# A change to a kernel

A Trainium2 kernel in Tile. Each change is traced through the code before it is run; then its result is given, and at the end why.

## The inputs

The reference program's inputs, by name, type and shape:

~~~text
x: float32 [1, 384, 192, 192]
L0_conv_w_qkv: float32 [1152, 384]
L0_conv_b_qkv: float32 [1152]
L0_conv_w_dw: float32 [1152, 1, 3, 3]
L0_conv_b_dw: float32 [1152]
L0_conv_w_proj: float32 [384, 384]
L0_conv_b_proj: float32 [384]
L0_conv_temperature: float32 [8, 1, 1]
L0_conv_a1: float32 [1]
L0_conv_a2: float32 [1]
L0_conv_a3: float32 [1]
L0_conv_a4: float32 [1]
L1_conv_w0: float32 [384, 1, 13, 13]
L1_conv_w1: float32 [384, 1, 5, 5]
L1_conv_w2: float32 [384, 1, 7, 7]
L1_conv_w3: float32 [384, 1, 5, 5]
L1_conv_w4: float32 [384, 1, 3, 3]
L1_conv_w5: float32 [384, 1, 3, 3]
L1_conv_w6: float32 [384, 1, 3, 3]
L1_conv_bn0: float32 [4, 384]
L1_conv_bn1: float32 [4, 384]
L1_conv_bn2: float32 [4, 384]
L1_conv_bn3: float32 [4, 384]
L1_conv_bn4: float32 [4, 384]
L1_conv_bn5: float32 [4, 384]
L1_conv_bn6: float32 [4, 384]
~~~

## The kernel

This version passes the check below. Parts that the changes do not touch are left out, as marked.

~~~python
from contextlib import ExitStack
import concourse.bass as bass
import concourse.tile as tile
from concourse import mybir
from concourse._compat import with_exitstack
F32 = mybir.dt.float32
AF = mybir.ActivationFunctionType
ALU = mybir.AluOpType
AX = mybir.AxisListType
PSUM = bass.MemoryType.PSUM
DRAM = bass.MemoryType.DRAM
P = 128
C = 384
NJ = C // P
H = W = 192
HW = H * W
HS = WS = 96
NG = 32
HEADS = 8
CH = C // HEADS
NPR = HEADS // 2
KEEP = (CH // 2, CH * 2 // 3, CH * 3 // 4, CH * 4 // 5)
BRANCHES = ((5, 1), (7, 1), (5, 2), (3, 3), (3, 4), (3, 5))
K0 = 13
PAD = K0 // 2
NS = 112
UQ = 4
MR = H // UQ
BR, BC = 8, 16
NT, NBQ = H // BR, W // BC
# ... lines 31 to 34 left out
ME = MR // NE
TE = NT // NE
WP = W + 16
ZS = 24 * BC
AV_BLOCKS = [
# ... lines 40 to 50 left out
def tile_attn_then_large_kernel_conv(ctx: ExitStack, tc: tile.TileContext, a: dict, out: bass.AP):
    nc = tc.nc
    x = a["x"]
    const = ctx.enter_context(tc.tile_pool(name="const", bufs=1))
    dram = ctx.enter_context(tc.tile_pool(name="dram", bufs=1, space=DRAM))
    sums = dram.tile([C, HS * WS], F32, name="sums")
    pds = [dram.tile([2, P, HS // 2 * WS], F32, name=f"pd{j}") for j in range(NJ)]
    zds = [dram.tile([P, UQ * 32, ZS], F32, name=f"zd{j}") for j in range(NJ)]
    KX = BC - 1 + K0 + 32 - K0
    wfd = dram.tile([C, KX * K0], F32, name="wfd")
    ident = const.tile([P, P], F32, name="ident")
# ... lines 62 to 67 left out
    def rsqrt(pool, v, eps, name, least=None):
        shape = list(v.shape)
        ve = pool.tile(shape, F32, name=f"{name}_ve")
        if least is None:
            nc.vector.tensor_scalar(ve, v, eps, None, ALU.add)
        else:
            nc.vector.tensor_scalar(ve, v, least, None, ALU.max)
        sd = pool.tile(shape, F32, name=f"{name}_sd")
        nc.scalar.activation(sd, ve, AF.Sqrt)
        r = pool.tile(shape, F32, name=f"{name}_r")
        nc.vector.reciprocal(r, sd)
        t = pool.tile(shape, F32, name=f"{name}_t")
        nc.vector.tensor_mul(t, r, r)
        nc.vector.tensor_mul(t, t, ve)
        nc.vector.tensor_scalar(t, t, -0.5, 1.5, ALU.mult, ALU.add)
        nc.vector.tensor_mul(r, r, t)
        return r
    def group_stats(pool, psum, mv, name):
        ps = psum.tile([NG, 1], F32, tag="gs", name=f"{name}_ps")
# ... lines 87 to 92 left out
        pb = psum.tile([P, NJ, 1], F32, tag="gs", name=f"{name}_pb")
# ... lines 94 to 101 left out
        pv = psum.tile([NG, 1], F32, tag="gs", name=f"{name}_pv")
# ... lines 103 to 107 left out
        sb = pool.tile([NG, 2], F32, name=f"{name}_sb")
# ... lines 109 to 112 left out
        pc = psum.tile([P, NJ, 2], F32, tag="gs", name=f"{name}_pc")
# ... lines 114 to 122 left out
    gn0 = const.tile([P, NJ, 2], F32, name="gn0")
    mv0 = const.tile([P, NJ, 2], F32, name="mv0")
    with (
        tc.tile_pool(name="s1", bufs=1) as s1,
        tc.tile_pool(name="sx", bufs=4) as sx,
        tc.tile_pool(name="s_ps", bufs=2, space=PSUM) as s_ps,
    ):
        stats = s1.tile([P, NJ, HW // 512, 6], F32, name="stats")
        FB = 4608
        for j in range(NJ):
            for b in range(HW // FB):
                xt = sx.tile([P, FB], F32, name=f"xs_{j}_{b}", tag="xs")
# ... lines 135 to 142 left out
        scale = rsqrt(s1, bn[:, :, 3, :], 1e-5, "bn")
        nc.vector.tensor_mul(scale, scale, bn[:, :, 0, :])
        sh = s1.tile([P, NJ, 7], F32, name="sh")
        nc.vector.tensor_mul(sh, bn[:, :, 2, :], scale)
        nc.vector.tensor_sub(sh, bn[:, :, 1, :], sh)
        nc.vector.tensor_reduce(shift, sh, AX.X, ALU.add)
        wf = s1.tile([P, NJ, KX, K0], F32, name="wf")
        nc.gpsimd.memset(wf, 0.0)
        wbs = []
        for i, (k, _) in enumerate(((K0, 1),) + BRANCHES):
# ... lines 153 to 156 left out
            wbs.append(wb)
        c0 = BC - 1
        for j in range(NJ):
            nc.vector.tensor_scalar(wf[:, j, c0 : c0 + K0, :], wbs[0][:, j], scale[:, j, 0:1], None, ALU.mult)
            for i, (k, r) in enumerate(BRANCHES):
                o = PAD - r * (k - 1) // 2
                n = r * (k - 1) + 1
                zv = wf[:, j, c0 + o : c0 + o + n : r, o : o + n : r]
                nc.vector.scalar_tensor_tensor(zv, wbs[i + 1][:, j], scale[:, j, i + 1 : i + 2], zv, ALU.mult, ALU.add)
        nc.gpsimd.dma_start(
            out=wfd.rearrange("(j p) s -> p j s", p=P), in_=wf.rearrange("p j x y -> p j (x y)")
        )
        for j in range(NJ):
            nc.vector.bn_aggr(mv0[:, j, :], stats[:, j].rearrange("p n s -> p (n s)"))
        nc.vector.tensor_copy(gn0, in_one(group_stats(s1, s_ps, mv0, "g0")))
    mv1 = const.tile([P, NJ, 2], F32, name="mv1")
# ... lines 173 to 515 stand in the diff
            tc.tile_pool(name="b1_ps", bufs=2, space=PSUM) as b1_ps,
        ):
            nc.sync.dma_start(out=bpj, in_=a["b_proj"])
            stats = b1.tile([P, NJ, NBB, 6], F32, name="stats_s")
            def load_sums(b):
                sm = bx.tile([P, NJ, NBK], F32, tag="sm", name=f"sm_{b}")
                nc.sync.dma_start(
                    out=sm, in_=sums[:, b * NBK : (b + 1) * NBK].rearrange("(j p) n -> p j n", p=P)
                )
                return sm
            with tc.manual_schedule():
                sms = [load_sums(b) for b in range(2)]
                for b in range(NBB):
                    if b + 2 < NBB:
                        sms.append(load_sums(b + 2))
                    pss = []
                    for i in range(NJ):
                        ps = b1_ps.tile([P, NBK], F32, tag=f"av{i}", name="av")
                        js = AV_BLOCKS[i]
                        for j in js:
                            nc.tensor.matmul(
                                ps,
                                lhsT=bd[:, j, i * P : (i + 1) * P],
                                rhs=v[:, j, b * RB : (b + 1) * RB, :].rearrange("p r w -> p (r w)"),
                                start=(j == js[0]),
                                stop=(j == js[-1]),
                            )
                        pss.append(ps)
# ... lines 544 to 547 left out
                    sm = sms.pop(0)
# ... lines 549 to 554 left out
            nc.vector.reciprocal(t, gn0[:, :, 0])
            nc.vector.tensor_scalar(quarter, t, 0.25, None, ALU.mult)
            nc.vector.tensor_mul(t, t, gn0[:, :, 1])
            nc.vector.tensor_sub(pre[:, :, 0], bpj, t)
            nc.vector.tensor_mul(t, mvs[:, :, 1], quarter)
            nc.vector.tensor_mul(t, t, quarter)
# ... lines 561 to 567 stand in the diff
        l1a = ctx_l1.enter_context(tc.tile_pool(name="l1a", bufs=1, side="right"))
        d1 = ctx_l1.enter_context(tc.tile_pool(name="d1", bufs=1, side="right"))
        d_ps = ctx_l1.enter_context(tc.tile_pool(name="d_ps", bufs=1, space=PSUM))
        l_ps = ctx_l1.enter_context(tc.tile_pool(name="l_ps", bufs=4, space=PSUM))
        par = l1.tile([P, KK, NJ, 2], F32, name="par")
        edge = l1.tile([P, 2, KK, NJ, 2], F32, name="edge")
        cb = l1.tile([P, C], F32, name="cb")
        xn, xp = [], []
        def patches(pool, i):
            t = pool.tile([P, ME + 1, WP], F32, name=f"xn{i}")
            nc.gpsimd.memset(t, 0.0)
            xn.append(t)
            t = pool.tile([P, CC, NQ, NBQ], F32, name=f"xp{i}")
            nc.gpsimd.memset(t, 0.0)
            xp.append(t)
        patches(l1, 0)
        mask = l1.tile([P, UQ, BC], F32, name="mask")
        nc.vector.tensor_copy(mask, ident.rearrange("p (u c) -> p u c", u=UQ)[:, :, PAD : PAD + BC])
        sdb = l1.tile([P, C], F32, name="sdb")
        inside = d1.tile([P, 2], F32, name="inside")
        nc.vector.tensor_reduce(inside[:, 0:1], ident.rearrange("p (a e) -> p e a", e=NE)[:, 1:NE], AX.XY, ALU.add)
# ... lines 589 to 591 left out
        idv = ident.rearrange("p (k c) -> p k c", c=CC)
        def derive(i, stats):
# ... lines 594 to 596 left out
            yield
            yield
# ... lines 599 to 607 left out
            js = range(max(0, i - 1), i + 1)
            for j in js:
# ... lines 610 to 614 left out
                ps = d_ps.tile([P, 2, P], F32, tag="gs", name=f"shp{j}")
# ... lines 616 to 632 left out
                        pp = d_ps.tile([P, KK, NJ * 2], F32, tag="gs", name="pp")
# ... lines 634 to 647 left out
        raws, ups, taps = {}, {}, {}
# ... lines 649 to 652 left out
        def load_rows(k):
# ... lines 654 to 659 left out
            j, kk = divmod(k, KK)
            pd = pds[j]
            for u in range(UQ):
                o = x.offset + k * CC * HW + (u - 2) * W
                rows = ME * UQ * W
# ... lines 665 to 686 left out
        def load_taps(k):
            wt = taps[k] = rotate("wt", k, [P, CC, ZS], 3)
            j, kk = divmod(k, KK)
# ... lines 690 to 701 left out
        def normalize1(k, i):
            j, kk = divmod(k, KK)
            raw, t = raws[k], xn[k % 2]
            m0, m1, pr = ((1, ME, par), (0, 1, edge[:, 0]), (ME, ME + 1, edge[:, 1]))[i]
            nc.scalar.activation(
# ... lines 707 to 709 left out
                bias=pr[:, kk, j, 1:2],
                scale=pr[:, kk, j, 0:1],
            )
        def arrange(k, n=ME):
            t, d = xn[k % 2], xp[k % 2]
            for s0, n in [(ME, 1)] + [(g, n) for g in range(0, ME, n)]:
                row = t[:, s0, :]
                at = d[:, :, 1 + s0, :]
# ... lines 718 to 726 left out
        def convolve(k, c, co):
            wt, d = taps[k], xp[k % 2]
            ps = l_ps.tile([P, NT, NBQ], F32, tag="conv", name="conv")
            for g in range(NGR):
                o = (NGR - 1 - g) * UQ * BC
                nc.tensor.matmul(
                    ps,
# ... lines 734 to 739 left out
            nc.scalar.activation(co[:, c], ps, AF.Identity, bias=cb[:, cc : cc + 1])
        def finish(k, co, lo):
            o = lo.tile([P, TE, 2, W], F32, tag="o", name=f"o_{k}")
            at, of = o[:, 0], co[:, :, 0, :]
            nc.vector.transpose(
                bass.AP(at.tensor, at.offset, [list(at.ap[0]), [2 * W, TE], [BC, NBQ], [W, 2], [1, BC]]),
                bass.AP(
                    of.tensor,
                    of.offset,
                    [list(of.ap[0]), [NBQ, TE], [1, NBQ], [NT * NBQ, CC], [TE * NBQ, NE]],
                ),
            )
            for u in range(UQ):
                nc.gpsimd.dma_start(
                    out=bass.AP(
                        out.tensor,
                        out.offset + k * CC * HW + 2 * u * W,
                        [[ME * UQ * W, CC * NE], [BR * W, TE], [1, 2 * W]],
                    ),
                    in_=o[u * 32 : (u + 1) * 32].rearrange("p t y w -> p t (y w)"),
                )
        running = []
        def advance():
            for g in list(running):
# ... lines 764 to 775 stand in the diff
                def load_sum(n):
                    i, b = divmod(n, NBB)
                    smj[n] = by.tile([P, NBK], F32, tag="smj", name=f"smj_{n}", bufs=5)
                    nc.sync.dma_start(out=smj[n], in_=sums[i * P : (i + 1) * P, b * NBK : (b + 1) * NBK])
                for n in range(4):
                    load_sum(n)
                for n in range(NJ * NBB):
                    i, b = divmod(n, NBB)
                    if n + 4 < NJ * NBB:
                        load_sum(n + 4)
                    if b == 0 and i > 0:
                        running.append(derive(i - 1, stats1))
                    advance()
                    ps = b2_ps.tile([P, NBK], F32, tag="pj", name="pj")
                    for j in range(NJ):
                        nc.tensor.matmul(
                            ps,
                            lhsT=wp[:, j, i * P : (i + 1) * P],
# ... lines 794 to 797 left out
                    pj = by.tile([P, 2, RB // 2, WS], F32, tag="pjs", name="pjs")
                    nc.scalar.activation(
                        pj.rearrange("p y r w -> p r y w"),
                        ps.rearrange("p (r y w) -> p r y w", y=2, w=WS),
                        AF.Identity,
                        bias=bpj[:, i : i + 1],
# ... lines 804 to 832 left out
    with (
        tc.tile_pool(name="l2", bufs=1) as l2,
        tc.tile_pool(name="more", bufs=1) as more,
        tc.tile_pool(name="lo", bufs=2) as lo,
    ):
        pools["more"] = more
        with tc.manual_schedule():
# ... lines 840 to 846 left out
            last = None
            for k in range(NK):
# ... lines 849 to 867 left out
                last = co
# ... lines 869 to 897 left out
    rows = np.zeros((NG, 2, NS), f)
# ... lines 899 to 911 left out
~~~

## The check

Each version is built for the chip and then run in the instruction-level simulator with its race detector on. The run must end, and the outputs must be finite and agree with the reference within bounds. A version can fail by a data race, a semaphore race, a deadlock, NaN or inf, wrong values, a read of memory that it has not written, or a refusal by the build. The simulator fills memory that was never written with NaN and refuses most reads of bytes that still belong to an earlier tile. Tile gives a tile its slot at its first write; tiles of one tag take their slots in the order in which the code first writes them, while other ready work may be reordered; a deadlock over slots is found when the kernel is built.

## Change 1, to the kernel above

~~~diff
--- before.py
+++ after.py
@@ -173,343 +173,403 @@
     pre = const.tile([P, NJ, 2], F32, name="pre")
     bpj = const.tile([P, NJ], F32, name="bpj")
     quarter = const.tile([P, NJ], F32, name="quarter")
-    ctx_z, ctx_bd, ctx_l1 = ExitStack(), ExitStack(), ExitStack()
+    ctx_bd, ctx_l1 = ExitStack(), ExitStack()
     with ExitStack() as ctx_v:
         vpool = ctx_v.enter_context(tc.tile_pool(name="vpool", bufs=1))
         NM = 3 * NJ
         R = 4
         NB = HS // R
         SR = 2
+        P2 = 2 * CH
+        NEG = -(2.0**127)
         v = vpool.tile([P, NJ, HS, WS], F32, name="v")
         ssq = vpool.tile([P, 2 * NJ, NB], F32, name="ssq")
-        with tc.tile_pool(name="gram", bufs=1, space=PSUM) as gps:
-            gram = gps.tile([2 * CH, NPR, 2 * CH], F32, name="gram")
-            with (
-                tc.tile_pool(name="a2", bufs=1) as a2,
-                tc.tile_pool(name="ax", bufs=4) as ax,
-                tc.tile_pool(name="aw", bufs=1) as aw,
-                tc.tile_pool(name="qkvps", bufs=2, space=PSUM) as qkvps,
-                tc.tile_pool(name="trps", bufs=2, space=PSUM) as trps,
-                tc.tile_pool(name="jps", bufs=1, space=PSUM) as jps,
-            ):
-                wq = a2.tile([P, NJ, 3 * C], F32, name="wq")
-                nc.sync.dma_start(out=wq, in_=a["wqkvT"].rearrange("(j p) o -> p j o", p=P))
-                bq = a2.tile([P, NM], F32, name="bq")
-                nc.scalar.dma_start(out=bq, in_=a["b_qkv"])
-                wd = a2.tile([P, NM, 9], F32, name="wd")
-                nc.scalar.dma_start(out=wd, in_=a["w_dw"].rearrange("(m p) t -> p m t", p=P))
-                bdw = a2.tile([P, NM], F32, name="bdw")
-                nc.scalar.dma_start(out=bdw, in_=a["b_dw"])
-                gap = a2.tile([P, 7 * BC], F32, name="gap")
-                nc.gpsimd.memset(gap, 0.0)
-                def clear(n):
-                    j, n = divmod(n, 2 * UQ)
-                    u, below = divmod(n, 2)
-                    o, k = ((4 + u + K0) * BC, 7 - u) if below else (0, 4 + u)
-                    zd = zds[j]
-                    nc.gpsimd.dma_start(
-                        out=bass.AP(
-                            zd.tensor, zd.offset + u * 32 * ZS + o, [[UQ * 32 * ZS, P], [ZS, 32], [1, k * BC]]
-                        ),
-                        in_=gap[:, : k * BC].unsqueeze(1).to_broadcast([P, 32, k * BC]),
+        ctx_a, ctx_qk = ExitStack(), ExitStack()
+        gps = ctx_a.enter_context(tc.tile_pool(name="gram", bufs=1, space=PSUM))
+        gram = gps.tile([2 * CH, NPR, 2 * CH], F32, name="gram")
+        a2 = ctx_a.enter_context(tc.tile_pool(name="a2", bufs=1))
+        ax = ctx_a.enter_context(tc.tile_pool(name="ax", bufs=4))
+        aw = ctx_a.enter_context(tc.tile_pool(name="aw", bufs=1))
+        qkvps = ctx_a.enter_context(tc.tile_pool(name="qkvps", bufs=2, space=PSUM))
+        a1 = ctx_qk.enter_context(tc.tile_pool(name="a1", bufs=1))
+        trps = ctx_qk.enter_context(tc.tile_pool(name="trps", bufs=2, space=PSUM))
+        jps = ctx_qk.enter_context(tc.tile_pool(name="jps", bufs=1, space=PSUM))
+        wqk = a1.tile([P, NJ, 2 * C], F32, name="wqk")
+        wv = a2.tile([P, NJ, C], F32, name="wv")
+        wqkv = a["wqkvT"].rearrange("(j p) o -> p j o", p=P)
+        nc.sync.dma_start(out=wqk, in_=wqkv[:, :, : 2 * C])
+        nc.sync.dma_start(out=wv, in_=wqkv[:, :, 2 * C :])
+        bq = a2.tile([P, NM], F32, name="bq")
+        nc.scalar.dma_start(out=bq, in_=a["b_qkv"])
+        wd = a2.tile([P, NM, 9], F32, name="wd")
+        nc.scalar.dma_start(out=wd, in_=a["w_dw"].rearrange("(m p) t -> p m t", p=P))
+        bdw = a2.tile([P, NM], F32, name="bdw")
+        nc.scalar.dma_start(out=bdw, in_=a["b_dw"])
+        gap = a2.tile([P, 7 * BC], F32, name="gap")
+        nc.gpsimd.memset(gap, 0.0)
+        def clear(n):
+            j, n = divmod(n, 2 * UQ)
+            u, below = divmod(n, 2)
+            o, k = ((4 + u + K0) * BC, 7 - u) if below else (0, 4 + u)
+            zd = zds[j]
+            nc.gpsimd.dma_start(
+                out=bass.AP(
+                    zd.tensor, zd.offset + u * 32 * ZS + o, [[UQ * 32 * ZS, P], [ZS, 32], [1, k * BC]]
+                ),
+                in_=gap[:, : k * BC].unsqueeze(1).to_broadcast([P, 32, k * BC]),
+            )
+        pool_t = []
+        for m in range(NM):
+            pt = (a1 if m < 2 * NJ else a2).tile([P, R + 2, WS + 2], F32, name=f"pooled{m}")
+            nc.gpsimd.memset(pt, 0.0)
+            pool_t.append(pt)
+        def rows(b):
+            k0 = 1 if b == 0 else 0
+            return k0, R - k0, R - k0 + (1 if b == NB - 1 else 0)
+        xts, accs = {}, {}
+        def load(B, sb):
+            row0 = (B % NB * R + sb * SR) * 2
+            xt = ax.tile([P, NJ, 2 * SR * W], F32, tag="xt", name=f"xt_{B}_{sb}")
+            nc.sync.dma_start(
+                out=xt,
+                in_=x[:, row0 * W : (row0 + 2 * SR) * W].rearrange("(j p) n -> p j n", p=P),
+            )
+            xts[B, sb] = xt
+        def normalize(B, sb, j):
+            xt = xts[B, sb]
+            nc.scalar.activation(xt[:, j], xt[:, j], AF.Identity, bias=gn0[:, j, 1:2], scale=gn0[:, j, 0:1])
+        def add_up(B, sb, j):
+            if (sb * NJ + j < 4) != (B < NB):
+                return
+            xv = xts[B, sb][:, j].rearrange("p (r y w x) -> p r y w x", r=SR, y=2, x=2)
+            t = aw.tile([P, SR, WS], F32, tag="sum", name="sum", bufs=2)
+            nc.gpsimd.tensor_add(t, xv[:, :, 0, :, 0], xv[:, :, 0, :, 1])
+            nc.gpsimd.tensor_add(t, t, xv[:, :, 1, :, 0])
+            nc.gpsimd.tensor_add(t, t, xv[:, :, 1, :, 1])
+            o = (B % NB * R + sb * SR) * WS
+            nc.gpsimd.dma_start(
+                out=sums[j * P : (j + 1) * P, o : o + SR * WS], in_=t.rearrange("p r w -> p (r w)")
+            )
+        def project(B, m, sb):
+            ps = qkvps.tile([P, SR, 512], F32, tag="qkv", name="qkv")
+            xt = xts[B, sb]
+            wq, mm = (wqk, m) if m < 2 * NJ else (wv, m - 2 * NJ)
+            for r in range(SR):
+                for j in range(NJ):
+                    nc.tensor.matmul(
+                        ps[:, r, : 2 * W],
+                        lhsT=wq[:, j, mm * P : (mm + 1) * P],
+                        rhs=xt[:, j, r * 2 * W : (r + 1) * 2 * W],
+                        start=(j == 0),
+                        stop=(j == NJ - 1),
                     )
-                pool_t = []
-                for m in range(NM):
-                    pt = a2.tile([P, R + 2, WS + 2], F32, name=f"pooled{m}")
-                    nc.gpsimd.memset(pt, 0.0)
-                    pool_t.append(pt)
-                def rows(b):
-                    k0 = 1 if b == 0 else 0
-                    return k0, R - k0, R - k0 + (1 if b == NB - 1 else 0)
-                xts, accs = {}, {}
-                def load(b, sb):
-                    row0 = (b * R + sb * SR) * 2
-                    xt = ax.tile([P, NJ, 2 * SR * W], F32, tag="xt", name=f"xt_{b}_{sb}")
-                    nc.sync.dma_start(
-                        out=xt,
-                        in_=x[:, row0 * W : (row0 + 2 * SR) * W].rearrange("(j p) n -> p j n", p=P),
+            return ps
+        def pool(m, sb, ps):
+            mx = aw.tile([P, SR, WS], F32, tag="mx", name="mx", bufs=2)
+            nc.vector.tensor_reduce(
+                mx,
+                ps[:, :, : 2 * W].rearrange("p r (y w x) -> p r w y x", y=2, x=2),
+                AX.XY,
+                ALU.max,
+            )
+            k = 2 + sb * SR
+            nc.scalar.activation(
+                pool_t[m][:, k : k + SR, 1 : 1 + WS], mx, AF.Identity, bias=bq[:, m : m + 1]
+            )
+        def begin(b, m):
+            k0, n, na = rows(b)
+            if m >= 2 * NJ:
+                o = b * R - 1 + k0
+                acc = v[:, m - 2 * NJ, o : o + na, :]
+            else:
+                acc = a1.tile([P, R + 1, WS], F32, name=f"acc_{b}_{m}", tag="acc", bufs=9)
+            accs[b, m] = acc
+            nc.scalar.activation(
+                acc[:, :na],
+                pool_t[m][:, k0 + 1 : k0 + 1 + na, 1 : 1 + WS],
+                AF.Identity,
+                bias=bdw[:, m : m + 1],
+                scale=wd[:, m, 4:5],
+            )
+        def taps(b, m, half):
+            k0, n, na = rows(b)
+            acc = accs[b, m]
+            for t in ((0, 1, 2, 3), (5, 6, 7, 8))[half]:
+                dy, dx = divmod(t, 3)
+                nt = na if dy < 2 else n
+                nc.vector.scalar_tensor_tensor(
+                    acc[:, :nt],
+                    pool_t[m][:, k0 + dy : k0 + dy + nt, dx : dx + WS],
+                    wd[:, m, t : t + 1],
+                    acc[:, :nt],
+                    ALU.mult,
+                    ALU.add,
+                )
+        def end(b, m):
+            if m < 2 * NJ:
+                na = rows(b)[2]
+                junk = jps.tile([P, R + 1, WS], F32, name=f"junk_{b}_{m}", tag="junk")
+                nc.scalar.activation(
+                    junk[:, :na], accs[b, m][:, :na], AF.Square, accum_out=ssq[:, m, b : b + 1]
+                )
+            if b < NB - 1:
+                pt = pool_t[m]
+                nc.scalar.copy(pt[:, 0:2, 1 : 1 + WS], pt[:, R : R + 2, 1 : 1 + WS])
+        def turn(b, i):
+            n = min(P, rows(b)[2] * WS - i * P)
+            qk = []
+            for s in range(2):
+                ps = trps.tile([P, C], F32, tag="tr", name="tr")
+                for j in range(NJ):
+                    acc = accs[b, s * NJ + j].rearrange("p r w -> p (r w)")
+                    nc.tensor.transpose(ps[:n, j * P : (j + 1) * P], acc[:, i * P : i * P + n], ident)
+                t = a1.tile([P, C], F32, tag=f"qk{s}", name=f"qk{s}")
+                nc.scalar.copy(t[:n], ps[:n])
+                qk.append(t)
+            return qk, n, (b, i) == (0, 0), (b, i) == (NB - 1, chunks(NB - 1) - 1)
+        def chunks(b):
+            return -(-rows(b)[2] * WS // P)
+        def add_gram(qk, n, first, last):
+            for pr in range(NPR):
+                cols = slice(pr * 2 * CH, (pr + 1) * 2 * CH)
+                nc.tensor.matmul(
+                    gram[:, pr, :],
+                    lhsT=qk[0][:n, cols],
+                    rhs=qk[1][:n, cols],
+                    start=(first and pr == 0),
+                    stop=(last and pr == NPR - 1),
+                    skip_group_check=True,
+                )
+        def strip(n):
+            j, q = divmod(n, NB // NJ)
+            ZQ = 32 * NJ // NB
+            c0 = q * ZQ
+            free = v.rearrange("p j h w -> p (j h w)")
+            src = free[:, : KX * K0]
+            if q == 0:
+                nc.sync.dma_start(out=src, in_=wfd[j * P : (j + 1) * P, :])
+            zd = zds[j]
+            o = (1 + n % 2) * ZQ * K0 * BC
+            z = free[:, o : o + ZQ * K0 * BC].rearrange("p (a z) -> p a z", a=ZQ)
+            nc.gpsimd.tensor_copy(
+                z.rearrange("p a (r x) -> p a r x", x=BC),
+                bass.AP(
+                    src.tensor,
+                    src.offset + (BC - 1 + c0) * K0 + K0 - 1,
+                    [list(src.ap[0]), [K0, ZQ], [-1, K0], [-K0, BC]],
+                ),
+            )
+            for u in range(UQ):
+                nc.gpsimd.dma_start(
+                    out=bass.AP(
+                        zd.tensor,
+                        zd.offset + (u * 32 + c0) * ZS + (4 + u) * BC,
+                        [[UQ * 32 * ZS, P], [ZS, ZQ], [1, K0 * BC]],
+                    ),
+                    in_=z,
+                )
+        def attend(c1, c_ps):
+            half = c1.tile([P2, 2], F32, name="half")
+            nc.sync.dma_start(out=half, in_=a["half"])
+            shid = c1.tile([P, 3 * P], F32, name="shid")
+            nc.sync.dma_start(out=shid, in_=a["shid"])
+            temp = c1.tile([P2, NPR], F32, name="temp")
+            tm = a["temperature"]
+            for s in range(2):
+                nc.sync.dma_start(
+                    out=temp[s * CH : (s + 1) * CH, :],
+                    in_=bass.AP(tm.tensor, tm.offset + s * NPR, [[0, CH], [1, NPR]]),
+                )
+            gain = c1.tile([P2, len(KEEP)], F32, name="gain")
+            nc.sync.dma_start(
+                out=gain, in_=bass.AP(a["gain"].tensor, a["gain"].offset, [[0, P2], [1, len(KEEP)]])
+            )
+            wide = c1.tile([P2, NPR, C], F32, name="wide")
+            nc.gpsimd.memset(wide, 0.0)
+            some = [c1.tile([P2, NPR, 8], F32, name=f"some{n}") for n in range(2)]
+            for t in some:
+                nc.gpsimd.memset(t, NEG)
+            yield
+            ss = c1.tile([P, 2 * NJ], F32, name="ss")
+            nc.vector.tensor_reduce(ss, ssq, AX.X, ALU.add)
+            nc.vector.tensor_scalar(ss, ss, 1e-24, None, ALU.max)
+            yield
+            rn = c1.tile([P, 2 * NJ], F32, name="rn")
+            nc.scalar.activation(rn, ss, AF.Sqrt)
+            yield
+            nc.vector.reciprocal(rn, rn)
+            t = c1.tile([P, 2 * NJ], F32, name="rnt")
+            nc.vector.tensor_mul(t, rn, rn)
+            nc.vector.tensor_mul(t, t, ss)
+            yield
+            nc.vector.tensor_scalar(t, t, -0.5, 1.5, ALU.mult, ALU.add)
+            nc.vector.tensor_mul(rn, rn, t)
+            yield
+            rb = c1.tile([P, NJ, P2], F32, name="rb")
+            nc.vector.tensor_copy(rb, rn[:, NJ:].unsqueeze(2).to_broadcast([P, NJ, P2]))
+            yield
+            yield
+            rkp = c_ps.tile([P2, C], F32, name="rkp", tag="att")
+            for j in range(NJ):
+                nc.tensor.matmul(rkp[:, j * P : (j + 1) * P], lhsT=rb[:, j], rhs=ident, start=True, stop=True)
+            rqp = c_ps.tile([P2, NPR], F32, name="rqp", tag="att")
+            for pr in range(NPR):
+                js = [j for j in range(NJ) if abs(P2 * pr - P * j) < P]
+                for j in js:
+                    o = P + P2 * pr - P * j
+                    nc.tensor.matmul(
+                        rqp[:, pr : pr + 1],
+                        lhsT=shid[:, o : o + P2],
+                        rhs=rn[:, j : j + 1],
+                        start=(j == js[0]),
+                        stop=(j == js[-1]),
                     )
-                    xts[b, sb] = xt
-                def normalize(b, sb, j):
-                    xt = xts[b, sb]
-                    nc.scalar.activation(xt[:, j], xt[:, j], AF.Identity, bias=gn0[:, j, 1:2], scale=gn0[:, j, 0:1])
-                def add_up(b, sb, j):
-                    xv = xts[b, sb][:, j].rearrange("p (r y w x) -> p r y w x", r=SR, y=2, x=2)
-                    t = aw.tile([P, SR, WS], F32, tag="sum", name="sum", bufs=2)
-                    nc.gpsimd.tensor_add(t, xv[:, :, 0, :, 0], xv[:, :, 0, :, 1])
-                    nc.gpsimd.tensor_add(t, t, xv[:, :, 1, :, 0])
-                    nc.gpsimd.tensor_add(t, t, xv[:, :, 1, :, 1])
-                    o = (b * R + sb * SR) * WS
-                    nc.gpsimd.dma_start(
-                        out=sums[j * P : (j + 1) * P, o : o + SR * WS], in_=t.rearrange("p r w -> p (r w)")
+            rk = c1.tile([P2, NPR, P2], F32, name="rk")
+            nc.scalar.copy(rk.rearrange("p a b -> p (a b)"), rkp)
+            yield
+            rqt = c1.tile([P2, NPR], F32, name="rqt")
+            nc.vector.tensor_copy(rqt, rqp)
+            gs = c1.tile([P2, NPR, P2], F32, name="gs")
+            nc.vector.tensor_mul(gs, gram, rk)
+            yield
+            s = c1.tile([P2, NPR, CH], F32, name="s")
+            nc.vector.tensor_scalar(s, gs[:, :, 0:CH], half[:, 0:1], None, ALU.mult)
+            nc.vector.scalar_tensor_tensor(s, gs[:, :, CH:P2], half[:, 1:2], s, ALU.mult, ALU.add)
+            yield
+            bc = [P2, NPR, CH]
+            nc.vector.tensor_mul(s, s, rqt.unsqueeze(2).to_broadcast(bc))
+            nc.vector.tensor_mul(s, s, temp.unsqueeze(2).to_broadcast(bc))
+            yield
+            mx = c1.tile([P2, NPR], F32, name="mxs")
+            nc.vector.tensor_reduce(mx, s, AX.X, ALU.max)
+            e = c1.tile([P2, NPR, CH], F32, name="e")
+            nc.vector.tensor_sub(e, s, mx.unsqueeze(2).to_broadcast(bc))
+            nc.scalar.activation(e, e, AF.Exp)
+            yield
+            at = c1.tile([P2, NPR, CH], F32, name="at")
+            def soft(i, left):
+                me = c1.tile([P2, NPR, CH], F32, name=f"me{i}")
+                nc.vector.scalar_tensor_tensor(me, left, NEG, e, ALU.is_equal, ALU.mult)
+                zs = c1.tile([P2, NPR], F32, name=f"zs{i}")
+                nc.vector.tensor_reduce(zs, me, AX.X, ALU.add)
+                nc.vector.reciprocal(zs, zs)
+                yield
+                nc.vector.tensor_scalar(zs, zs, gain[:, i : i + 1], None, ALU.mult)
+                zb = zs.unsqueeze(2).to_broadcast(bc)
+                if i == 0:
+                    nc.vector.tensor_mul(at, me, zb)
+                else:
+                    nc.vector.tensor_mul(me, me, zb)
+                    nc.vector.tensor_add(at, at, me)
+                yield
+            left, taken = s, 0
+            top = c1.tile([P2, NPR, 8], F32, name="top")
+            for i, kk in enumerate(KEEP):
+                while taken < kk:
+                    n = min(8, kk - taken)
+                    rest = c1.tile([P2, NPR, CH], F32, name=f"left{i}_{taken}")
+                    for pr in range(NPR):
+                        nc.vector.max(top[:, pr], left[:, pr])
+                        which = top
+                        if n < 8:
+                            which = some[i % 2]
+                            nc.vector.tensor_copy(which[:, pr, :n], top[:, pr, :n])
+                        nc.vector.match_replace(rest[:, pr], which[:, pr], left[:, pr], NEG)
+                        yield
+                    left, taken = rest, taken + n
+                yield from soft(i, left)
+            for pr in range(NPR):
+                for h in range(2):
+                    o = pr * P2 + h * CH
+                    nc.vector.tensor_scalar(wide[:, pr, o : o + CH], at[:, pr, :], half[:, h : h + 1], None, ALU.mult)
+                yield
+            yield
+            for j in range(NJ):
+                bp = c_ps.tile([P, C], F32, name=f"bdp{j}", tag="att")
+                for pr in range(NPR):
+                    nc.tensor.matmul(
+                        bp[:, pr * P2 : (pr + 1) * P2],
+                        lhsT=wide[:, pr, j * P : (j + 1) * P],
+                        rhs=ident[:P2, :P2],
+                        start=True,
+                        stop=True,
                     )
-                def project(b, m, sb):
-                    ps = qkvps.tile([P, SR, 512], F32, tag="qkv", name="qkv")
-                    xt = xts[b, sb]
-                    for r in range(SR):
-                        for j in range(NJ):
-                            nc.tensor.matmul(
-                                ps[:, r, : 2 * W],
-                                lhsT=wq[:, j, m * P : (m + 1) * P],
-                                rhs=xt[:, j, r * 2 * W : (r + 1) * 2 * W],
-                                start=(j == 0),
-                                stop=(j == NJ - 1),
-                            )
-                    return ps
-                def pool(b, m, sb, ps):
-                    mx = aw.tile([P, SR, WS], F32, tag="mx", name="mx", bufs=2)
-                    nc.vector.tensor_reduce(
-                        mx,
-                        ps[:, :, : 2 * W].rearrange("p r (y w x) -> p r w y x", y=2, x=2),
-                        AX.XY,
-                        ALU.max,
-                    )
-                    k = 2 + sb * SR
-                    nc.scalar.activation(
-                        pool_t[m][:, k : k + SR, 1 : 1 + WS], mx, AF.Identity, bias=bq[:, m : m + 1]
-                    )
-                def begin(b, m):
-                    k0, n, na = rows(b)
-                    if m >= 2 * NJ:
-                        o = b * R - 1 + k0
-                        acc = v[:, m - 2 * NJ, o : o + na, :]
-                    else:
-                        acc = aw.tile([P, R + 1, WS], F32, name=f"acc_{b}_{m}", tag="acc", bufs=7)
-                    accs[b, m] = acc
-                    nc.scalar.activation(
-                        acc[:, :na],
-                        pool_t[m][:, k0 + 1 : k0 + 1 + na, 1 : 1 + WS],
-                        AF.Identity,
-                        bias=bdw[:, m : m + 1],
-                        scale=wd[:, m, 4:5],
-                    )
-                def taps(b, m, half):
-                    k0, n, na = rows(b)
-                    acc = accs[b, m]
-                    for t in ((0, 1, 2, 3), (5, 6, 7, 8))[half]:
-                        dy, dx = divmod(t, 3)
-                        nt = na if dy < 2 else n
-                        nc.vector.scalar_tensor_tensor(
-                            acc[:, :nt],
-                            pool_t[m][:, k0 + dy : k0 + dy + nt, dx : dx + WS],
-                            wd[:, m, t : t + 1],
-                            acc[:, :nt],
-                            ALU.mult,
-                            ALU.add,
-                        )
-                def end(b, m):
-                    if m < 2 * NJ:
-                        na = rows(b)[2]
-                        junk = jps.tile([P, R + 1, WS], F32, name=f"junk_{b}_{m}", tag="junk")
-                        nc.scalar.activation(
-                            junk[:, :na], accs[b, m][:, :na], AF.Square, accum_out=ssq[:, m, b : b + 1]
-                        )
-                    if b < NB - 1:
-                        pt = pool_t[m]
-                        nc.scalar.copy(pt[:, 0:2, 1 : 1 + WS], pt[:, R : R + 2, 1 : 1 + WS])
-                def turn(b, i):
-                    n = min(P, rows(b)[2] * WS - i * P)
-                    qk = []
-                    for s in range(2):
-                        ps = trps.tile([P, C], F32, tag="tr", name="tr")
-                        for j in range(NJ):
-                            acc = accs[b, s * NJ + j].rearrange("p r w -> p (r w)")
-                            nc.tensor.transpose(ps[:n, j * P : (j + 1) * P], acc[:, i * P : i * P + n], ident)
-                        t = aw.tile([P, C], F32, tag=f"qk{s}", name=f"qk{s}")
-                        nc.scalar.copy(t[:n], ps[:n])
-                        qk.append(t)
-                    return qk, n, (b, i) == (0, 0), (b, i) == (NB - 1, chunks(NB - 1) - 1)
-                def chunks(b):
-                    return -(-rows(b)[2] * WS // P)
-                def add_gram(qk, n, first, last):
-                    for pr in range(NPR):
-                        cols = slice(pr * 2 * CH, (pr + 1) * 2 * CH)
-                        nc.tensor.matmul(
-                            gram[:, pr, :],
-                            lhsT=qk[0][:n, cols],
-                            rhs=qk[1][:n, cols],
-                            start=(first and pr == 0),
-                            stop=(last and pr == NPR - 1),
-                            skip_group_check=True,
-                        )
-                NU = 2 * NM
-                late = {}
-                def at(step, f, *args):
-                    late.setdefault(step, []).append((f, args))
-                turned = []
-                def turn_next(b, i):
-                    turned.append(turn(b, i))
-                def gram_next():
-                    add_gram(*turned.pop(0))
-                with tc.manual_schedule():
-                    for b in range(2):
-                        for sb in range(2):
-                            load(b, sb)
-                    for sb in range(2):
-                        for j in range(NJ):
-                            normalize(0, sb, j)
-                            add_up(0, sb, j)
-                    for s in range(NB * NU):
-                        b, u = divmod(s, NU)
-                        m, sb = divmod(u, 2)
-                        if u == 0 and 1 <= b < NB - 1:
-                            for i in range(2):
-                                load(b + 1, i)
-                        for f, args in late.pop(s, ()):
-                            f(*args)
-                        pool(b, m, sb, project(b, m, sb))
-                        if u == 4 and b < NJ * 2 * UQ:
-                            clear(b)
-                        if 9 <= u < 15 and b + 1 < NB:
-                            normalize(b + 1, *divmod(u - 9, NJ))
-                            at(s + 1, add_up, b + 1, *divmod(u - 9, NJ))
-                        if sb == 1:
-                            at(s + 1, begin, b, m)
-                            for half in range(2):
-                                at(s + 2 + half, taps, b, m, half)
-                            at(s + 4, end, b, m)
-                            if m == 2 * NJ - 1:
-                                for i in range(chunks(b)):
-                                    at(s + 4 + 2 * i, turn_next, b, i)
-                                    at(s + 5 + 2 * i, gram_next)
-                    for s in sorted(late):
-                        for f, args in late[s]:
-                            f(*args)
-            zp = ctx_z.enter_context(tc.tile_pool(name="zp", bufs=1, side="right"))
-            wf = zp.tile([P, NJ, KX, K0], F32, name="wf")
-            nc.sync.dma_start(
-                out=wf.rearrange("p j x y -> p j (x y)"), in_=wfd.rearrange("(j p) s -> p j s", p=P)
-            )
-            ZQ = 8
-            for j in range(NJ):
-                for c0 in range(0, 32, ZQ):
-                    src, zd = wf[:, j], zds[j]
-                    z = zp.tile([P, ZQ, K0 * BC], F32, name=f"z_{j}_{c0}", tag="z", bufs=3)
-                    nc.gpsimd.tensor_copy(
-                        z.rearrange("p a (r x) -> p a r x", x=BC),
-                        bass.AP(
-                            src.tensor,
-                            src.offset + (BC - 1 + c0) * K0 + K0 - 1,
-                            [list(src.ap[0]), [K0, ZQ], [-1, K0], [-K0, BC]],
-                        ),
-                    )
-                    for u in range(UQ):
-                        nc.gpsimd.dma_start(
-                            out=bass.AP(
-                                zd.tensor,
-                                zd.offset + (u * 32 + c0) * ZS + (4 + u) * BC,
-                                [[UQ * 32 * ZS, P], [ZS, ZQ], [1, K0 * BC]],
-                            ),
-                            in_=z,
-                        )
-            P2 = 2 * CH
-            bdp = ctx_bd.enter_context(tc.tile_pool(name="bdp", bufs=1))
-            bd = bdp.tile([P, NJ, C], F32, name="bd")
-            with (
-                tc.tile_pool(name="c1", bufs=1) as c1,
-                tc.tile_pool(name="c2", bufs=2) as c2,
-                tc.tile_pool(name="c_ps", bufs=1, space=PSUM) as c_ps,
-            ):
-                half = c1.tile([P2, 2], F32, name="half")
-                nc.sync.dma_start(out=half, in_=a["half"])
-                shid = c1.tile([P, 3 * P], F32, name="shid")
-                nc.sync.dma_start(out=shid, in_=a["shid"])
-                lower = c1.tile([P2, CH, CH], F32, name="lower")
-                nc.sync.dma_start(
-                    out=lower.rearrange("p a b -> p (a b)"),
-                    in_=bass.AP(a["lower"].tensor, a["lower"].offset, [[0, P2], [1, CH * CH]]),
-                )
-                temp = c1.tile([P2, NPR], F32, name="temp")
-                tm = a["temperature"]
-                for s in range(2):
-                    nc.scalar.dma_start(
-                        out=temp[s * CH : (s + 1) * CH, :],
-                        in_=bass.AP(tm.tensor, tm.offset + s * NPR, [[0, CH], [1, NPR]]),
-                    )
-                gain = c1.tile([P2, len(KEEP)], F32, name="gain")
-                nc.scalar.dma_start(
-                    out=gain, in_=bass.AP(a["gain"].tensor, a["gain"].offset, [[0, P2], [1, len(KEEP)]])
-                )
-                ss = c1.tile([P, 2 * NJ], F32, name="ss")
-                nc.vector.tensor_reduce(ss, ssq, AX.X, ALU.add)
-                rn = rsqrt(c1, ss, 0.0, "rn", least=1e-24)
-                rkp = c_ps.tile([P2, C], F32, name="rkp")
+                yield
+                nc.scalar.copy(bd[:, j, :], bp)
+                yield
+        late = {}
+        def at(step, f, *args):
+            late.setdefault(step, []).append((f, args))
+        turned = []
+        def turn_next(b, i):
+            turned.append(turn(b, i))
+        def gram_next():
+            add_gram(*turned.pop(0))
+        attention = []
+        def begin_attention():
+            nonlocal bd
+            ctx_qk.close()
+            bd = ctx_bd.enter_context(tc.tile_pool(name="bdp", bufs=1, side="right")).tile([P, NJ, C], F32, name="bd")
+            c1 = ctx_qk.enter_context(tc.tile_pool(name="c1", bufs=1))
+            c_ps = ctx_qk.enter_context(tc.tile_pool(name="c_ps", bufs=2, space=PSUM))
+            attention.append(attend(c1, c_ps))
+        bd = None
+        steps = [
+            (B, u, (2 * NJ if B >= NB else 0) + u // 2, u % 2)
+            for B in range(2 * NB)
+            for u in range(2 * NJ if B >= NB else 4 * NJ)
+        ]
+        with tc.manual_schedule():
+            for B in range(2):
+                for sb in range(2):
+                    load(B, sb)
+            for sb in range(2):
                 for j in range(NJ):
-                    rb = c2.tile([P, P2], F32, tag="rb", name=f"rb{j}")
-                    nc.vector.tensor_copy(rb, rn[:, NJ + j : NJ + j + 1].to_broadcast([P, P2]))
-                    nc.tensor.matmul(rkp[:, j * P : (j + 1) * P], lhsT=rb, rhs=ident, start=True, stop=True)
-                rqt = c1.tile([P2, NPR], F32, name="rqt")
-                for pr in range(NPR):
-                    rqp = c_ps.tile([P2, 1], F32, name=f"rqp{pr}", tag="rqp", bufs=2)
-                    js = [j for j in range(NJ) if abs(P2 * pr - P * j) < P]
-                    for j in js:
-                        o = P + P2 * pr - P * j
-                        nc.tensor.matmul(
-                            rqp, lhsT=shid[:, o : o + P2], rhs=rn[:, j : j + 1], start=(j == js[0]), stop=(j == js[-1])
-                        )
-                    nc.vector.tensor_copy(rqt[:, pr : pr + 1], rqp)
-                rk = c1.tile([P2, NPR, P2], F32, name="rk")
-                nc.vector.tensor_copy(rk.rearrange("p a b -> p (a b)"), rkp)
-                gs = c1.tile([P2, NPR, P2], F32, name="gs")
-                nc.vector.tensor_mul(gs, gram, rk)
-                s = c1.tile([P2, NPR, CH], F32, name="s")
-                nc.vector.tensor_scalar(s, gs[:, :, 0:CH], half[:, 0:1], None, ALU.mult)
-                nc.vector.scalar_tensor_tensor(s, gs[:, :, CH:P2], half[:, 1:2], s, ALU.mult, ALU.add)
-                bc = [P2, NPR, CH]
-                nc.vector.tensor_mul(s, s, rqt.unsqueeze(2).to_broadcast(bc))
-                nc.vector.tensor_mul(s, s, temp.unsqueeze(2).to_broadcast(bc))
-                rank = c1.tile([P2, NPR, CH], F32, name="rank")
-                for pr in range(NPR):
-                    si = s[:, pr, :].unsqueeze(1).to_broadcast([P2, CH, CH])
-                    sj = s[:, pr, :].unsqueeze(2).to_broadcast([P2, CH, CH])
-                    t0 = c2.tile([P2, CH, CH], F32, tag="t0", name=f"t0_{pr}")
-                    t1 = c2.tile([P2, CH, CH], F32, tag="t1", name=f"t1_{pr}")
-                    nc.vector.tensor_tensor(t0, si, sj, ALU.is_equal)
-                    nc.vector.tensor_mul(t0, t0, lower)
-                    nc.vector.tensor_tensor(t1, si, sj, ALU.is_gt)
-                    nc.vector.tensor_add(t0, t0, t1)
-                    nc.vector.tensor_reduce(rank[:, pr, :], t0, AX.X, ALU.add)
-                mx = c1.tile([P2, NPR], F32, name="mxs")
-                nc.vector.tensor_reduce(mx, s, AX.X, ALU.max)
-                e = c1.tile([P2, NPR, CH], F32, name="e")
-                nc.vector.tensor_sub(e, s, mx.unsqueeze(2).to_broadcast(bc))
-                nc.scalar.activation(e, e, AF.Exp)
-                at = c1.tile([P2, NPR, CH], F32, name="at")
-                for i, kk in enumerate(KEEP):
-                    me = c2.tile([P2, NPR, CH], F32, tag="me", name=f"me{i}")
-                    nc.vector.scalar_tensor_tensor(me, rank, float(kk), e, ALU.is_lt, ALU.mult)
-                    zs = c2.tile([P2, NPR], F32, tag="zs", name=f"zs{i}")
-                    nc.vector.tensor_reduce(zs, me, AX.X, ALU.add)
-                    nc.vector.reciprocal(zs, zs)
-                    nc.vector.tensor_scalar(zs, zs, gain[:, i : i + 1], None, ALU.mult)
-                    zb = zs.unsqueeze(2).to_broadcast(bc)
-                    if i == 0:
-                        nc.vector.tensor_mul(at, me, zb)
-                    else:
-                        nc.vector.tensor_mul(me, me, zb)
-                        nc.vector.tensor_add(at, at, me)
-                wide = c1.tile([P2, NPR, C], F32, name="wide")
-                nc.gpsimd.memset(wide, 0.0)
-                for pr in range(NPR):
+                    normalize(0, sb, j)
+                    add_up(0, sb, j)
+            for s, (B, u, m, sb) in enumerate(steps):
+                b = B % NB
+                if u == 0 and 1 <= B < 2 * NB - 1:
+                    for i in range(2):
+                        load(B + 1, i)
+                for f, args in late.pop(s, ()):
+                    f(*args)
+                if attention:
+                    next(attention[0], None)
+                pool(m, sb, project(B, m, sb))
+                if B < NB and u == 4:
+                    clear(b)
+                if B < NB and u == 6:
+                    strip(b)
+                if B + 1 < 2 * NB:
+                    ahead = (u - 6,) if B < NB else (2 * u - 6, 2 * u - 5)
+                    for n in ahead:
+                        if 0 <= n < 2 * NJ:
+                            normalize(B + 1, *divmod(n, NJ))
+                            at(s + 1, add_up, B + 1, *divmod(n, NJ))
+                if sb == 1:
+                    at(s + 1, begin, b, m)
                     for h in range(2):
-                        o = pr * P2 + h * CH
-                        nc.vector.tensor_scalar(
-                            wide[:, pr, o : o + CH], at[:, pr, :], half[:, h : h + 1], None, ALU.mult
-                        )
-                for j in range(NJ):
-                    bp = c_ps.tile([P, C], F32, name=f"bdp{j}", tag="bdp", bufs=2)
-                    for pr in range(NPR):
-                        nc.tensor.matmul(
-                            bp[:, pr * P2 : (pr + 1) * P2],
-                            lhsT=wide[:, pr, j * P : (j + 1) * P],
-                            rhs=ident[:P2, :P2],
-                            start=True,
-                            stop=True,
-                        )
-                    nc.vector.tensor_copy(bd[:, j, :], bp)
+                        at(s + 2 + h, taps, b, m, h)
+                    at(s + 4, end, b, m)
+                    if m == 2 * NJ - 1:
+                        for i in range(chunks(b)):
+                            at(s + 4 + 2 * i, turn_next, b, i)
+                            at(s + 5 + 2 * i, gram_next)
+                        if b == NB - 1:
+                            at(s + 5 + 2 * i, begin_attention)
+            for s in sorted(late):
+                for f, args in late[s]:
+                    f(*args)
+            assert next(attention[0], attention) is attention
+        ctx_qk.close()
+        ctx_a.close()
         RB = 4
         NBK = RB * WS
         NBB = HS // RB
+        b2 = ctx_v.enter_context(tc.tile_pool(name="b2", bufs=1))
+        wp = b2.tile([P, NJ, C], F32, name="wp")
+        nc.sync.dma_start(out=wp, in_=a["wprojT"].rearrange("(j p) o -> p j o", p=P))
         with (
             tc.tile_pool(name="b1", bufs=1) as b1,
             tc.tile_pool(name="bx", bufs=3) as bx,
@@ -561,7 +621,6 @@
             nc.vector.tensor_sub(pre[:, :, 1], mv0[:, :, 1], t)
             nc.vector.memset(mv1, 1.0)
         ctx_bd.close()
-        ctx_z.close()
         NK = C // CC
         KK = P // CC
         l1 = ctx_l1.enter_context(tc.tile_pool(name="l1", bufs=1, side="right"))
@@ -764,12 +823,9 @@
                 if next(g, running) is running:
                     running.remove(g)
         with (
-            tc.tile_pool(name="b2", bufs=1) as b2,
             tc.tile_pool(name="by", bufs=3) as by,
             tc.tile_pool(name="b2_ps", bufs=3, space=PSUM) as b2_ps,
         ):
-            wp = b2.tile([P, NJ, C], F32, name="wp")
-            nc.sync.dma_start(out=wp, in_=a["wprojT"].rearrange("(j p) o -> p j o", p=P))
             stats1 = l1.tile([P, NJ, NBB, 6], F32, name="stats_t")
             with tc.manual_schedule():
                 smj = {}
~~~

### Trace

**Step 1. Hunks in order.**
- `ctx_z` is gone.
- `wq` is split into `wqk` (pool `a1`) and `wv` (`a2`). `pooled0..5`, `acc` (now `bufs=9`) and `qk0/qk1` move to `a1`.
- The single sweep becomes two: B = 0..23 for m = 0..5, and B = 24..47 for m = 6..8. `load`, `normalize`, `add_up` and `project` take B.
- `strip(n)` builds `zds` with scratch inside `v`. The `zp` pool goes.
- `attend` is a generator with pools `c1` and `c_ps` (tag `att`, 2 slots). `rank` and `lower` are replaced by `max` and `match_replace`.
- `bdp` moves to the right side.
- `b2`/`wp` opens before `b1`. The old `b2` goes.

**Step 2. PSUM.** `gram` is 4·96·4 = 1536 B, one bank. `qkv` is [2,512] fp32, two banks, times 2 = 4. `tr` takes 2 banks and `junk` (480 fp32) takes 1. The total is 8. After `ctx_qk.close()` three banks are free and `att` takes two. Each matmul output stays within a bank: `ps[:, r, :384]`, `rkp` 384, `rqp` 4.

**Step 3. SBUF at the first sweep, in bytes.** `v` 110592, `ssq` 576, `wv` 4608, `bq`+`wd`+`bdw`+`gap` padded 64+352+64+448 = 928, three `pooled` at 2368 = 7104, `xt` 4·9216 = 36864, `sum` and `mx` 3072. In `a1`: `wqk` 9216, six `pooled` 14208, `acc` 9·1920 = 17280, `qk` 3072. The sum is 207520. Printed constants: `ident` 512 and six small tiles of 32, giving 208224. The usable limit is about 208 KiB, so about 4,600 remain. The passing code used 3840 less here, from `acc` at 7 slots. Lines 62 to 67 hold other constants and are left out, so the sum cannot be finished; the printed part fits.

**Step 4. Do nine `acc` slots suffice?** For block b, m=5 finishes at s = 12b+11. A middle block has na=4, 384/128 = 3 chunks, so `turn_next` falls at s+4, s+6, s+8, the last being u=7 of the next block. New accumulators begin at u=2, 4, 6, three of them: 6+3 = 9. The tenth begins at u=8, after the last turn. Block 0 has 288 columns, also 3 chunks. Block 23 has 480 columns, 4 chunks, and no accumulator follows it. Nothing waits on a later instruction.

**Step 5. Does anything use `a1`, `trps` or `jps` after they close?** For b=23, s=287. `end` for m=5 runs at 291, turns at 291, 293, 295, 297, and the last `gram_next` at 298. `begin_attention` is put at s+5+2·3 = 298 and appended after that `gram_next`. Later steps have m ≥ 6: `wv`, `a2` pooled tiles, and accumulators in `v`. The stack order holds too: `ctx_qk` was entered last on the left, and `bdp` is on the right. `c1` and `c_ps` close before `ctx_a`.

**Step 6. `xt` ring of four.** Loads 0 and 1 come first; at u=0 of B, from 1 to 46, B+1 is loaded into the slots of B-1. The last reader of B-1 is its last `project`, or `add_up(B-1, …)`, done by u=0 of block B-1. `add_up(B,5)` comes after the load at u=0 of B but reads block B, a different pair. In the second sweep `ahead` gives (0,1), (2,3), (4,5) at u=3, 4, 5, so all six normalizes precede the next block. At B=23, u=6..11 prepares B=24.

**Step 7. Is all of `sums` written?** The test `(sb*NJ+j < 4) != (B < NB)` returns on mismatch. Indices 0..3 are kept in sweep one and 4, 5 in sweep two, over all 24 blocks. Each stripe is written once.

**Step 8. `strip` in `v`.** ZQ = 32·3//24 = 4. `src` is columns 0..610; `z` is 832..1663 or 1664..2495, disjoint. For c0=28 the highest read is (15+28+3)·13+12 = 610; for c0=0 the lowest is 0. Strips 0, 8, 16 load `wfd`, and 24 strips cover 3·8·4 rows of `zds`, 32 per `j` for each `u`. Each `zd` write is [128,4,208], matching `z`. The last strip is at B=23, u=6; the first `begin` into `v` is in B=24. Both go through the one tile `v`, so Tile orders each outgoing DMA before the later `begin` that overwrites its bytes, and each reload of `src` after the `tensor_copy` that reads it. Afterwards `begin` writes rows 0..2, then 3..6, up to 91..95, so no scratch survives.

**Step 9. Pooled rows in six-step blocks.** For m=8, sb=1 is u=5: begin at 6, taps at 7 and 8, end (the halo copy) at 9; the next pool of m=8 is at relative 10. For m=6 the end is at 5 and the next pool at 6. Late work is issued before `pool`, so the halo is taken in time.

**Step 10. Generator length.** Twelve yields stand before the selection. Selection: 24 takes 3 rounds of 4, then 32, 36 and 38 take one round each, 24 yields, plus 8 from `soft`: 44. `wide` adds 4, then 1, then 6: 55. Calls run from step 298 to 431, which is 134, so it is exhausted and the final assert holds. `bd = None` sits in the enclosing function, so `nonlocal` resolves.

**Step 11. Selection values.** Eight maxima are marked with NEG per round. For n=4, `some[0]` holds four values and four NEG; for n=2, `some[1]` holds two and six NEG. Matching NEG and replacing it with NEG changes nothing. `left == NEG` is then exactly the top kk, since -(2^127) is exact in fp32 and finite. The cumulative sets equal rank < kk. Every column of `top`, `rest` and `some` is written before its read.

**Step 12. PSUM groups in `attend`.** `rqp` puts four groups in one bank. A `start` clears the bank's bits, as the Trainium skill's PSUM page says, but not data, and each group stops before the next starts; js for pr=1 is (0,1), consecutive. `rkp` and `bp` use single matmuls. `gram` keeps its first-only start. `tensor_mul(gs, gram, rk)` has one PSUM input. `rkp` gives rn[b] on each row through `rb` and `ident`, as before. `bp` 0 takes the slot of `rkp`, already copied by ScalarE, which Tile orders.

**Step 13. `b2` and the right side.** `wp` adds 4608 in the `b1` phase, where `zp` (7332 plus three `z` of 6656) has gone. `ctx_bd.close()` precedes `l1` on the right. The matmuls of the projection still find `wp`, filled by DMA.

**Step 14. Weighing.** No fault was followed to a failure. The riskiest new access is the scratch in `v`; `strip(b)` under `B < NB`, with `begin` reaching `v` only for `m >= 2 * NJ`, closes it. What remains open is the unseen constant space and the builder's handling of pools opened within the manual schedule. The forecast is a pass.

Verdict before the run: it passes the check (chance of passing: 82 in 100).

### Result

The version passed the check.

## Why change 1 passed

A near version deadlocked:

~~~text
DeadlockException: Deadlock detected!
Tile xt_3_0_1051 (needed by I-1052, InstDMACopy from kernel.py::234) is waiting for a slot of tag 'xt' of pool 'ax' (bufs=4); all of that tag's slots are held by xt_1_0_525, xt_1_1_527, xt_2_0_768, xt_2_1_770.
Tile acc_1_1_858 (needed by I-859, InstActivation from kernel.py::288) is waiting for a slot of tag 'acc' of pool 'a1' (bufs=7); all of that tag's slots are held by acc_0_0_575, acc_0_1_605, acc_0_2_639, acc_0_3_692, acc_0_4_737, acc_0_5_776, acc_1_0_809.
If the tiles on a line above must be live at the same time, raise bufs= for their tag or give some of them another tag.
  line 971, in kernel: with tile.TileContext(nc) as tc:
~~~

From that version to this one (the hunks that bear on the fault; 4 others are left out):

~~~diff
--- before.py
+++ after.py
@@ -195,5 +195,4 @@
         trps = ctx_qk.enter_context(tc.tile_pool(name="trps", bufs=2, space=PSUM))
         jps = ctx_qk.enter_context(tc.tile_pool(name="jps", bufs=1, space=PSUM))
-        zp = ctx_z.enter_context(tc.tile_pool(name="zp", bufs=1, side="right"))
         wqk = a1.tile([P, NJ, 2 * C], F32, name="wqk")
         wv = a2.tile([P, NJ, C], F32, name="wv")
@@ -284,5 +283,5 @@
                 acc = v[:, m - 2 * NJ, o : o + na, :]
             else:
-                acc = a1.tile([P, R + 1, WS], F32, name=f"acc_{b}_{m}", tag="acc", bufs=7)
+                acc = a1.tile([P, R + 1, WS], F32, name=f"acc_{b}_{m}", tag="acc", bufs=9)
             accs[b, m] = acc
             nc.scalar.activation(
@@ -346,11 +345,11 @@
             ZQ = 32 * NJ // NB
             c0 = q * ZQ
+            free = v.rearrange("p j h w -> p (j h w)")
+            src = free[:, : KX * K0]
             if q == 0:
-                wfj[0] = zp.tile([P, KX, K0], F32, name=f"wf{j}", tag="wf")
-                nc.sync.dma_start(
-                    out=wfj[0].rearrange("p x y -> p (x y)"), in_=wfd[j * P : (j + 1) * P, :]
-                )
-            src, zd = wfj[0], zds[j]
-            z = zp.tile([P, ZQ, K0 * BC], F32, name=f"z_{n}", tag="z")
+                nc.sync.dma_start(out=src, in_=wfd[j * P : (j + 1) * P, :])
+            zd = zds[j]
+            o = (1 + n % 2) * ZQ * K0 * BC
+            z = free[:, o : o + ZQ * K0 * BC].rearrange("p (a z) -> p a z", a=ZQ)
             nc.gpsimd.tensor_copy(
                 z.rearrange("p a (r x) -> p a r x", x=BC),
~~~

The place most easily broken is the `acc` ring. In the first sweep a block is 12 steps, while `turn_next` still runs at `s + 4 + 2 * i` after m=5. For block 0 that is steps 15, 17 and 19, and every turn reads all six accumulators. `begin` for block 1 comes at steps 14, 16 and 18, so 6 + 3 = 9 tiles are live, and the tenth begins at step 20. `bufs=9` covers exactly this.

The near version had `bufs=7`. `acc_1_0` took the seventh slot at step 14. `acc_1_1` at step 16 then needed a slot that only the turn at step 19 frees, and `tc.manual_schedule()` keeps the written order. The message lists exactly those seven holders. `xt_3_0` likely waits as a consequence, since block 1's later reads of `xt_1_*` are stuck behind it.

The old kernel passed with 7 because its blocks had 18 steps: block 0's last turn was step 19 and `acc_1_0` began at step 20.

Scratch inside `v` makes the room. The near `zp` tiles pad to 2464 + 3328 = 5792 bytes, and 208224 + 5792 = 214016 exceeds the limit of about 208 KiB. No run of nine slots beside `zp` is shown. The deciding rule, that a tile waits for a free slot of its tag, comes from the message.

On a chip. No chip run of this version is shown, and a pass in the simulator leaves that open.

The trace in hindsight. The forecast was right. Step 4 decided it: turns at s+4, s+6 and s+8 against begins at u=2, 4 and 6 give nine, and the near deadlock confirms that more than seven were needed. Step 3's space sum rested on constants in left-out lines; the pass settles that the rest fits. It also settles Step 14's doubt about pools opened within the manual schedule. Step 14 named the scratch in `v` as the riskiest access, although the ring with no spare slot was the tighter place; Step 4 had already closed it.

To carry over. When a software-pipelined loop under a manual schedule is split so that its blocks get shorter but the delays of late work stay fixed, recount the live tiles of each tag from the last delayed reader to the next block's first writes, and check the count against `bufs`.
